# A change to a kernel

A Trainium2 kernel in raw Bass. Each change is traced through the code before it is run; then its result is given, and at the end why.

## The kernel

This version passes the check below. Parts that the changes do not touch are left out, as marked.

~~~python
from contextlib import ExitStack
import concourse.bass as bass
from concourse import mybir
P = 128
ALU = mybir.AluOpType
ACT = mybir.ActivationFunctionType
AX = mybir.AxisListType
F32 = mybir.dt.float32
F16 = mybir.dt.float16
BF16 = mybir.dt.bfloat16
I16 = mybir.dt.int16
I32 = mybir.dt.int32
LN_EPS = 1e-5
AMAX_FLOOR = 1e-8
W_LEVELS = 127.0
# ... lines 16 to 19 left out
def flamingo_kernel(nc, x, ctx_kv, seg, g_xattn, g_ffn, w_q, w_kv, w_o, w_in, b_in, w_out, b_out, out):
    NB, LQ, D = x.shape
    LKV = ctx_kv.shape[1]
    F = w_in.shape[1]
    H, HD = 16, D // 16
    KW = 4
    U = LKV + KW - 1
    C = D // P
    FC = F // P
    TB = LQ // P
    NT = NB * TB
    NP = NT // 2
    NG = NT // 4
    GT = 4 * P
    SCALE = float(HD) ** -0.5
    with ExitStack() as ctx:
        def sem(name):
            return ctx.enter_context(nc.semaphore(name))
        base = (nc.sbuf_base + 63) // 64 * 64
        size = {F32: 4, I32: 4, F16: 2, BF16: 2, I16: 2}
        class Region:
            def __init__(self, start, length):
                self.at, self.end = start, start + length
            def put(self, name, shape, dt):
                n = size[dt]
                for d in shape[1:]:
                    n *= d
                off = (self.at + 31) // 32 * 32
                self.at = off + n
                assert self.at <= self.end, (name, self.at - self.end)
                return nc.alloc_sbuf_tensor_at(name, shape, dt, offset=off)
        HID = FC * GT * 4 * NG
# ... lines 52 to 56 left out
        a_r = Region(base, HID - XN2T)
        x2_r = Region(base + HID - XN2T, XN2T)
        pre_r = Region(base + HID - XN2T, XN2T)
# ... lines 60 to 65 left out
        win8 = keep_r.put("win8", [P, C, F], F16)
        wout8 = keep_r.put("wout8", [P, FC, D], F16)
        ident = keep_r.put("ident", [P, P], F32)
# ... lines 69 to 76 left out
        amax_wout = keep_r.put("amax_wout", [P, FC], F32)
        sc_win = keep_r.put("sc_win", [P, FC], F32)
        sc_wout = keep_r.put("sc_wout", [P, FC], F32)
        rel_wout = keep_r.put("rel_wout", [P, FC], F32)
        top_wout = keep_r.put("top_wout", [P, 3], F32)
# ... lines 82 to 86 left out
        consts = keep_r.put("consts", [P, 16], F32)
        ones = keep_r.put("ones", [P, P], F32)
        diag = keep_r.put("diag", [P, P], F32)
        onehot = a_r.put("onehot", [U, KW, NT * P], BF16)
        kvtab = a_r.put("kvtab", [U, NB, 2, 2 * D], F16)
        wqT = a_r.put("wqT", [P, C, D], F32)
        woT = a_r.put("woT", [P, C, D], F32)
# ... lines 94 to 116 stand in the diff
        wout_ld = pre2_r.put("wout_ld", [P, FC, D], F32)
        w_i16 = pre2_r.put("w_i16", [P, FC, D], I16)
        win_f16 = pre2_r.put("win_f16", [P, FC, D], F16)
        seg_t = keep_r.put("seg_t", [P, NT], I32)
        seg_f = keep_r.put("seg_f", [P, NT], F32)
        jo = keep_r.put("jo", [U, KW], F32)
        kvp = keep_r.put("kvp", [U, 4, NB], F32)
# ... lines 124 to 132 left out
        bank23 = ctx.enter_context(nc.psum_tensor("bank23", [P, 1024], F32))
        bank45 = ctx.enter_context(nc.psum_tensor("bank45", [P, 1024], F32))
        bank67 = ctx.enter_context(nc.psum_tensor("bank67", [P, 1024], F32))
# ... lines 136 to 142 stand in the diff
        s_small, s_gate = sem("bin_loaded"), sem("gates_bout_loaded")
        s_ident0, s_ident, s_jo = sem("ident_zeroed"), sem("ident_ready"), sem("jo_ready")
        s_const = sem("consts_ready")
# ... lines 146 to 148 left out
        s_wqTp, s_wqT, s_woTp, s_woT = sem("wqT_in_psum"), sem("wqT_ready"), sem("woT_in_psum"), sem("woT_ready")
        s_kv, s_kvscale, s_kvhi, s_kvlo = sem("kv_in_psum"), sem("kv_scales"), sem("kv_hi_ready"), sem("kv_lo_ready")
        s_oh, s_neg = sem("onehot_ready"), sem("neg_ready")
        s_winTp, s_winq, s_w8p, s_w8 = sem("winT_in_psum"), sem("win_quantised"), sem("win8_in_psum"), sem("win8_ready")
        s_wout8, s_rel = sem("wout8_ready"), sem("wout_row_ratio")
# ... lines 154 to 162 stand in the diff
        s_kp, s_prod, s_red = sem("k_in_psum"), sem("qk_products"), sem("scores_summed")
        s_masked, s_smax, s_shift = sem("scores_masked"), sem("score_max"), sem("scores_shifted")
        s_exp, s_ssum, s_srec, s_p = sem("exp_ready"), sem("exp_sum"), sem("exp_sum_inv"), sem("probs_ready")
        s_vp, s_vc2 = sem("v_in_psum"), sem("v_copied")
        s_pv, s_pv2, s_o = sem("pv_products"), sem("pv_halves"), sem("o_tile_ready")
        s_oTp, s_oT, s_yp, s_x1 = sem("oT_in_psum"), sem("oT_ready"), sem("attn_out_in_psum"), sem("x1_ready")
        s_xn2, s_xn2Tp, s_xn2T = sem("xn2_ready"), sem("xn2T_in_psum"), sem("xn2T_ready")
# ... lines 170 to 177 left out
        s_wrow, s_wall = sem("wout_amax_diagonal"), sem("wout_amax_in_psum")
# ... lines 179 to 181 left out
        s_hused, s_acc, s_ys = sem("hidden_chunk_used"), sem("out_in_psum"), sem("out_scaled")
        s_base, s_out = sem("residual_stored"), sem("last_group_ready")
        s_stored = [sem("stored_even"), sem("stored_odd")]
# ... lines 185 to 191 stand in the diff
            return f - sum(a < f for a in ON_ACT)
        def first(u, n):
            return not isinstance(u, int) or u >= n
# ... lines 195 to 218 left out
        def _(pool):
# ... lines 220 to 230 left out
            def inv_std1(b):
                at = slice(b * TB, (b + 1) * TB)
                if b == 0:
                    pool.wait_ge(s_mv1, 1)
                    pool.tensor_tensor(ve1[:, at], mv1[:, at, 1], consts[:, 0:TB], ALU.add).then_inc(s_ve1, 1)
                else:
                    pool.wait_ge(s_ssq1, 2 * b)
                    pool.tensor_scalar(ve1[:, at], ssq1[:, at], 1.0 / D, LN_EPS, ALU.mult, ALU.add).then_inc(s_ve1, 1)
                pool.wait_ge(s_ve1, b + 1)
                pool.tensor_tensor(rstd1[:, at], ve1[:, at], consts[:, TB:2 * TB], ALU.pow).then_inc(s_rstd1, 1)
            def inv_std2(u, k):
                pool.wait_ge(s_mv, u + 1)
# ... lines 243 to 276 stand in the diff
                v = xres[:, 4 * g:4 * g + 4, :]
                pool.wait_ge(s_xq, min(g + 3, NG + 1))
                pool.tensor_tensor(v, v, bout[:].unsqueeze(1).broadcast_to([P, 4, D]), ALU.add).then_inc(s_x1b, 1)
            pool.wait_ge(s_base, 16 * (NG - 1))
            for g in range(NG - 1):
                b, t0 = g * 4 // TB, g * 4 % TB
                pool.wait_ge(s_ys, 4 * g + 4)
                pool.dma_start(out_d[b, :, t0:t0 + 4, :], y[g % 2][:], accum_op=ALU.add).then_inc(s_stored[g % 2], 16)
        @block.scalar
        def _(act):
# ... lines 287 to 294 left out
            def copy(dst, src):
                return act.activation(dst, src, ACT.Copy)
            def hold(i):
                if not isinstance(i, int):
                    act.sem_inc(s_pace[1], 1)
            act.wait_ge(s_ctxTp, 1)
# ... lines 301 to 309 stand in the diff
                act.wait_ge(s_winsc, hf + 1)
                for f in range(hf * FC // 2, (hf + 1) * FC // 2):
                    at = f % (FC // 2) * D
                    ins = act.activation(w_i16[:, f, :], wide[hf][:, at:at + D], ACT.Copy, scale=sc_win[:, f:f + 1])
                ins.then_inc(s_winq, 1)
                act.wait_ge(s_winq, 2 * hf + 1)
                fs = slice(hf * FC // 2, (hf + 1) * FC // 2)
                copy(win_f16[:, fs, :], w_i16[:, fs, :]).then_inc(s_winq, 1)
            def norm2(u, k):
                if first(u, 2):
                    act.wait_ge(s_xn2Tp, u - 1)
                    act.wait_ge(s_xmax, u - 1)
                act.wait_ge(s_nb, u + 1)
                for t in range(2 if u < NP - 1 else 1):
                    ins = act.activation(xn2[k][:, t, :], xres[:, 2 * u + t, :], ACT.Identity,
                                         bias=nbias[k][:, t:t + 1], scale=rstd[k][:, t:t + 1])
                ins.then_inc(s_xn2, 1)
            def evac_oT(u, k):
# ... lines 328 to 344 stand in the diff
                copy(xn2T[:, u // 2, :, k * 2 * P:(k + 1) * 2 * P], ps_t.rearrange("p (c n) -> p c n", c=C)).then_inc(s_xn2T, 1)
            def evac_xT(u, k):
                act.wait_ge(s_xTp, u + 1)
                if first(u, 2):
                    act.wait_ge(s_qp, u - 1)
                copy(xT[k][:].rearrange("p c n -> p (c n)"), ps_t).then_inc(s_xT, 1)
            def evac_q(u, k):
                act.wait_ge(s_qp, u + 1)
                if first(u, 2):
                    act.wait_ge(s_prod, 2 * u - 2)
                act.wait_ge(s_rstd1, u // (TB // 2) + 1)
                for t in range(2):
# ... lines 357 to 362 stand in the diff
                if n:
                    act.wait_ge(s_ssq1, n)
                at = slice(b * TB + half * (TB // 2), b * TB + (half + 1) * (TB // 2))
                for t in range(at.start, at.stop):
                    ins = act.activation(unread[0][:, t % (TB // 2), :], xres[:, t, :], ACT.Copy, accum_out=sum1[:, t:t + 1])
                ins.then_inc(s_sum1, 1)
                act.wait_ge(s_sum1, n + 1)
                act.activation(nmean1[:, at], sum1[:, at], ACT.Copy, scale=-1.0 / D).then_inc(s_nmean1, 1)
                act.wait_ge(s_nmean1, n + 1)
                for t in range(at.start, at.stop):
# ... lines 373 to 402 stand in the diff
            kv_high(0)
            kv_high(1)
# ... lines 405 to 426 stand in the diff
            def gelu(g, k):
                for f in range(FC):
                    act.wait_ge(s_z, g * FC + f + 1)
                    hold(g)
                    bank = wide[f // 2 % 4][:, (f % 2) * 512:(f % 2) * 512 + GT]
                    act.activation(hidden[:, g, f, :], bank, ACT.Gelu, bias=bin_[:, f:f + 1],
                                   scale=zscale[:, f:f + 1]).then_inc(s_h, 1)
# ... lines 434 to 475 left out
        def _(pe):
# ... lines 477 to 490 left out
            def weight_T(dst, ld, landed, n, done):
                pe.wait_ge(landed, n)
                for r in range(C):
                    for c in range(C):
                        mm = pe.transpose(dst[:, c * D + r * P:c * D + (r + 1) * P], ld[:, r, c * P:(c + 1) * P], ident[:])
                mm.then_inc(done, 1)
            pe.wait_ge(s_ctxT, 2)
            pe.wait_ge(s_wkvT, 1)
            def project_kv(b):
                t, c0 = kv_ap[b]
                for c in range(C):
                    mm = pe.matmul(t[0:U, c0:c0 + 2 * D], ctxT[:, c, b * U:(b + 1) * U], wkvT[:, c, :],
                                   start=(c == 0), stop=(c == C - 1))
# ... lines 504 to 521 stand in the diff
                b = u // (TB // 2)
                for off in range(KW):
                    for part in range(2):
                        mm = pe.matmul(dst[:, off * D:(off + 1) * D],
                                       onehot[:, off, bass.ds(tile * P, P)], kvtab[:, b, part, col:col + D],
                                       start=(part == 0), stop=(part == 1))
                mm.then_inc(done, 1)
            def gather_k(u, t):
                n = 2 * u + t
                if first(n, 1):
                    pe.wait_ge(s_prod, n)
                gather(ps_k, 0, u, t, s_kp)
            def gather_v(u, t):
                n = 2 * u + t
                if first(n, 1):
                    pe.wait_ge(s_vc2, n)
                gather(ps_v, D, u, t, s_vp)
            def project(dst, src, w, done):
                for t in range(2):
                    for c in range(C):
                        mm = pe.matmul(dst[:, t * D:(t + 1) * D], src[:, c, t * P:(t + 1) * P], w[:, c, :],
                                       start=(c == 0), stop=(c == C - 1))
                mm.then_inc(done, 1)
            def attn_out(u, k):
                pe.wait_ge(s_oT, u + 1)
# ... lines 547 to 568 stand in the diff
                    for c in range(C):
                        mm = pe.transpose(ps_t[:, c * 2 * P + t * P:c * 2 * P + (t + 1) * P],
                                          xres[:, 2 * u + t, c * P:(c + 1) * P], ident[:])
                mm.then_inc(s_xTp, 1)
            def queries(u, k):
                pe.wait_ge(s_xT, u + 1)
                if first(u, 1):
                    pe.wait_ge(s_q, u)
# ... lines 577 to 598 stand in the diff
                        fc = hf * (FC // 2) + f
                        mm = pe.transpose(wide[hf][:, f * D + c * P:f * D + (c + 1) * P], win_ld[:, c, fc * P:(fc + 1) * P], ident[:])
                mm.then_inc(s_winTp, 1)
            def win_back(hf):
                pe.wait_ge(s_winq, 2 * hf + 2)
                w8p = bank67[:, hf * 512:(hf + 1) * 512].bitcast(F16).rearrange("p (c f) -> p c f", c=C)
                for f in range(FC // 2):
                    for c in range(C):
                        mm = pe.transpose(w8p[:, c, f * P:(f + 1) * P], win_f16[:, hf * (FC // 2) + f, c * P:(c + 1) * P], ident16[:])
                mm.then_inc(s_w8p, 1)
            transpose_x(0, 0)
            weight_T(ps_y, wo_ld, s_wo, 16, s_woTp)
            pe.wait_ge(s_wqT, 1)
            queries(0, 0)
            pe.wait_ge(s_woT, 1)
# ... lines 614 to 653 stand in the diff
            def expand(g, k):
                if first(g, 1):
                    pe.wait_ge(s_xq, g + 2)
                for f in range(FC):
                    if isinstance(g, int) and g == 0 and f % (FC // 2) == 0:
                        pe.wait_ge(s_w8, 2 * f // FC + 1)
# ... lines 660 to 705 left out
        def _(dve):
            chain = [0]
            def link(ins):
                chain[0] += 1
                ins.then_inc(s_vc, 1)
                dve.wait_ge(s_vc, chain[0])
# ... lines 712 to 725 left out
            def stats2(u, k):
                dve.wait_ge(s_x1, u + 1)
                for t in range(2):
                    ins = dve.bn_stats(bn2[k][:, t, :], xres[:, 2 * u + t, :])
                ins.then_inc(s_bn2, 1)
            def aggregate(u, k):
                dve.wait_ge(s_bn2, u + 1)
                if u >= 2:
                    dve.wait_ge(s_nb, u - 1)
                for t in range(2):
                    ins = dve.bn_aggr(mv[k][:, t, :], bn2[k][:, t, :])
                ins.then_inc(s_mv, 1)
            def norm_bias(u, k):
                dve.wait_ge(s_rstd, u + 1)
                if u >= 2:
                    dve.wait_ge(s_xn2, u - 1)
                for t in range(2):
                    ins = dve.tensor_scalar(nbias[k][:, t:t + 1], mv[k][:, t, 0:1], rstd[k][:, t:t + 1], -1.0, ALU.mult, ALU.mult)
                ins.then_inc(s_nb, 1)
            def centre_wq():
# ... lines 746 to 750 left out
                ins.then_inc(s_wqc, 1)
            def qk(u, k, t):
                n = 2 * u + t
                dve.wait_ge(s_q, u + 1)
                dve.wait_ge(s_kp, n + 1)
                dve.tensor_tensor(prod[t][:], ps_k[:].rearrange("p (o d) -> p o d", o=KW),
                                  q[k][:, t, :].unsqueeze(1).broadcast_to([P, KW, D]), ALU.mult).then_inc(s_prod, 1)
# ... lines 758 to 780 stand in the diff
            def probs(u, k):
# ... lines 782 to 788 stand in the diff
                dve.wait_ge(s_p, NP)
                dve.tensor_tensor(prod[1][:].rearrange("p o (h d) -> p (o h) d", h=H), ps_v[:].rearrange("p (n d) -> p n d", d=HD),
                                  pr[k][:, 1].rearrange("p o h -> p (o h)").unsqueeze(2).broadcast_to([P, KW * H, HD]),
                                  ALU.mult).then_inc(s_lastpv, 1)
                dve.wait_ge(s_lastpv, 1)
                dve.wait_ge(s_oTp, u - 1)
                dve.tensor_reduce(o[k][:, 1, :], prod[1][:].rearrange("p o d -> p d o"), AX.X, ALU.add).then_inc(s_olast, 1)
            def residual(u, k):
                xv = xres[:, bass.ds(2 * u, 2), :].rearrange("p t d -> p (t d)")
                dve.wait_ge(s_yp, u + 1)
                hold(u)
                dve.scalar_tensor_tensor(out=xv, in0=ps_y, scalar=tanhs[:, 0:1], in1=xv, op0=ALU.mult,
                                         op1=ALU.add).then_inc(s_x1, 1)
            def largest(u, k):
                dve.wait_ge(s_xn2, u + 1)
# ... lines 804 to 859 stand in the diff
                dve.scalar_tensor_tensor(out=kvtab[:, b, 1, :], in0=t[0:U, c0:c0 + 2 * D], scalar=kvp[:, 2, b:b + 1],
                                         in1=kvtab[:, b, 0, :], op0=ALU.mult, op1=ALU.subtract).then_inc(s_kvlo, 1)
            def win_amax(hf):
                v = slice(hf * FC // 2, (hf + 1) * FC // 2)
                dve.wait_ge(s_winTp, hf + 1)
                link(dve.tensor_reduce(amax_win[:, v], wide[hf][:].rearrange("p (f d) -> p f d", f=FC // 2), AX.X, ALU.max,
                                       apply_absolute_value=True))
            def win_levels(hf):
                v = slice(hf * FC // 2, (hf + 1) * FC // 2)
                link(dve.tensor_scalar(amax_win[:, v], amax_win[:, v], AMAX_FLOOR, None, ALU.max))
                link(dve.reciprocal(sc_win[:, v], amax_win[:, v]))
                dve.tensor_scalar(sc_win[:, v], sc_win[:, v], W_LEVELS, None, ALU.mult).then_inc(s_winsc, 1)
            dve.wait_ge(s_wkvTp, 1)
# ... lines 873 to 881 stand in the diff
            dve.wait_ge(s_segt, 16)
            link(dve.tensor_scalar(seg_f[:], seg_t[:], 0.0, None, ALU.max))
            for off in range(KW):
# ... lines 885 to 933 stand in the diff
            win_amax(1)
            norm_bias(NP - 1, 1)
            dve.wait_ge(s_nb, NP)
            dve.wait_ge(s_xn2Tp, NP - 2)
            dve.tensor_scalar(xn2[1][:, 1, :], xres[:, 2 * NP - 1, :], rstd[1][:, 1:2], nbias[1][:, 1:2], ALU.mult,
                              ALU.add).then_inc(s_xn2b, 1)
# ... lines 940 to 1058 left out
~~~

## The check

Each version is built for the chip and then run in the instruction-level simulator with its race detector on. The run must end, and the outputs must be finite and agree with the reference within bounds. A version can fail by a data race, a semaphore race, a deadlock, NaN or inf, wrong values, a read of memory that it has not written, or a refusal by the build. The simulator fills memory that was never written with NaN and refuses most reads of bytes that still belong to an earlier tile.

## Change 1, to the kernel above

~~~diff
--- before.py
+++ after.py
@@ -94,23 +94,25 @@
         def pair(name, shape, dt=F32):
             return [a_r.put(f"{name}{i}", shape, dt) for i in range(2)]
         xT, q = pair("xT", [P, C, 2 * P]), pair("q", [P, 2, D])
-        prod, vsel = pair("prod", [P, KW, D]), pair("vsel", [P, KW, D])
+        prod = pair("prod", [P, KW, D])
+        vsel = [a_r.put(f"vsel{i}", [P, KW, D], F32) for i in range(4)]
         o, oT, xn2 = pair("o", [P, 2, D]), pair("oT", [P, C, 2 * P]), pair("xn2", [P, 2, D])
-        s, e, pr = pair("s", [P, 2, KW, H]), pair("e", [P, 2, KW, H]), pair("pr", [P, 2, KW, H])
+        pr = pair("pr", [P, 2, KW, H])
         smax, ssum, srec = pair("smax", [P, 2, H]), pair("ssum", [P, 2, H]), pair("srec", [P, 2, H])
         bn1 = a_r.put("bn1", [P, TB, 6], F32)
         mv1, ve1, rstd1 = a_r.put("mv1", [P, NT, 2], F32), a_r.put("ve1", [P, NT], F32), a_r.put("rstd1", [P, NT], F32)
         sum1, nmean1, ssq1 = a_r.put("sum1", [P, NT], F32), a_r.put("nmean1", [P, NT], F32), a_r.put("ssq1", [P, NT], F32)
-        unread = [a_r.put(f"unread{i}", [P, TB // 2, D], BF16) for i in range(2)]
         bn2 = pair("bn2_", [P, 2, 6])
-        mv, ve, rstd, nbias = pair("mv", [P, 2, 2]), pair("ve", [P, 2]), pair("rstd", [P, 2]), pair("nbias", [P, 2])
+        mv, rstd, nbias = pair("mv", [P, 2, 2]), pair("rstd", [P, 2]), pair("nbias", [P, 2])
         wq_mean = a_r.put("wq_mean", [P, C], F32)
         ctxT = a_r.put("ctxT", [P, C, NB * U], F32)
         wkvT = pre2_r.put("wkvT", [P, C, 2 * D], F32)
         seg_i = pre_r.put("seg_i", [U, NB * LQ], I32)
-        seg_b = pre_r.put("seg_b", [U, NB * LQ], BF16)
+        late_r = Region(pre_r.at, TB * D * 2)
+        unread = [late_r.put(f"unread{i}", [P, TB // 2, D], BF16) for i in range(2)]
         wkv_ld = pre_r.put("wkv_ld", [P, 2 * C, D], F32)
         ctx_ld = pre_r.put("ctx_ld", [U, NB, D], F32)
+        seg_b = pre_r.put("seg_b", [U, NB * LQ], BF16)
         wq_ld = pre2_r.put("wq_ld", [P, C, D], F32)
         wo_ld = pre2_r.put("wo_ld", [P, C, D], F32)
         win_ld = pre2_r.put("win_ld", [P, C, F], F32)
@@ -136,7 +138,8 @@
         wide = [bank01, bank23, bank45, bank67]
         ps_k, ps_v = bank01, bank23
         ps_t, ps_q = bank45[:, 0:512], bank45[:, 512:1024]
-        ps_o, ps_y = bank67[:, 0:512], bank67[:, 512:1024]
+        ps_w, ps_y = bank67[:, 0:512], bank67[:, 512:1024]
+        sc = [bank67[:, k * 2 * KW * H:(k + 1) * 2 * KW * H].rearrange("p (t o h) -> p t o h", t=2, o=KW) for k in range(2)]
         s_x = [sem(f"x_loaded{b}") for b in range(NB)]
         s_ctx, s_wkv, s_segb, s_segt = sem("ctx_loaded"), sem("wkv_loaded"), [sem(f"segb_loaded{b}") for b in range(NB)], sem("segt_loaded")
         s_wq, s_wo, s_win, s_wout = sem("wq_loaded"), sem("wo_loaded"), sem("win_loaded"), sem("wout_loaded")
@@ -154,9 +157,10 @@
         s_tanh = sem("tanh_ready")
         s_vc = sem("vector_setup_chain")
         s_bn1, s_mv1, s_ve1, s_rstd1 = sem("stats1_parts"), sem("mean_var1_ready"), sem("var1_eps_ready"), sem("rstd1_ready")
+        s_bn2 = sem("stats2_parts")
         s_sum1, s_nmean1, s_ssq1 = sem("x_sums"), sem("x_minus_means"), sem("x_square_sums")
-        s_bn2 = sem("stats2_parts")
-        s_mv, s_ve, s_rstd, s_nb = sem("mean_var_ready"), sem("var_eps_ready"), sem("rstd_ready"), sem("norm_bias_ready")
+        s_segc = sem("segments_clamped")
+        s_mv, s_rstd, s_nb = sem("mean_var_ready"), sem("rstd_ready"), sem("norm_bias_ready")
         s_wqc = sem("wq_centred")
         s_xTp, s_xT = sem("xT_in_psum"), sem("xT_ready")
         s_qp, s_q = sem("q_in_psum"), sem("q_ready")
@@ -185,7 +189,8 @@
         s_last = [sem("last_half0_stored"), sem("last_half1_stored")]
         x_d = x.rearrange("b (p t) d -> b p t d", p=P)
         out_d = out.rearrange("b (p t) d -> b p t d", p=P)
-        kv_ap = [((bank23, bank67)[b // 2], b % 2 * 512) for b in range(NB)]
+        kv_ap = [(bank23, 0), (bank23, 512), (bank67, 512), (bank67, 512)]
+        kv_scaled = (1, 1, 2, 3)
         ON_ACT = (3, FC - 1)
         BIN_AT = NB * U
         def by_dve(f):
@@ -243,34 +248,40 @@
                 if u >= 2:
                     pool.wait_ge(s_nb, u - 1)
                     pool.wait_ge(s_xn2, u - 1)
-                pool.tensor_tensor(ve[k][:], mv[k][:, :, 1], consts[:, 0:2], ALU.add).then_inc(s_ve, 1)
-                pool.wait_ge(s_ve, u + 1)
-                pool.tensor_tensor(rstd[k][:], ve[k][:], consts[:, TB:TB + 2], ALU.pow).then_inc(s_rstd, 1)
+                pool.tensor_scalar(rstd[k][:], mv[k][:, :, 1], LN_EPS, -0.5, ALU.add, ALU.pow).then_inc(s_rstd, 1)
             def weigh_v(u, k, t):
                 n = 2 * u + t
-                v3 = vsel[t][:].rearrange("p o (h d) -> p (o h) d", h=H)
+                v = vsel[n % 4]
+                v3 = v[:].rearrange("p o (h d) -> p (o h) d", h=H)
                 pool.wait_ge(s_vc2, n + 1)
                 pool.wait_ge(s_p, u + 1)
                 pool.tensor_tensor(v3, v3, pr[k][:, t].rearrange("p o h -> p (o h)").unsqueeze(2).broadcast_to([P, KW * H, HD]),
                                    ALU.mult).then_inc(s_pv, 1)
                 pool.wait_ge(s_pv, n + 1)
-                pool.tensor_tensor(vsel[t][:, 0:2, :], vsel[t][:, 0:2, :], vsel[t][:, 2:4, :], ALU.add).then_inc(s_pv2, 1)
+                pool.tensor_tensor(v[:, 0:2, :], v[:, 0:2, :], v[:, 2:4, :], ALU.add).then_inc(s_pv2, 1)
                 pool.wait_ge(s_pv2, n + 1)
                 if first(u, 2):
                     pool.wait_ge(s_oTp, u - 1)
-                pool.tensor_tensor(o[k][:, t, :], vsel[t][:, 0, :], vsel[t][:, 1, :], ALU.add).then_inc(s_o, 1)
+                pool.tensor_tensor(o[k][:, t, :], v[:, 0, :], v[:, 1, :], ALU.add).then_inc(s_o, 1)
+            def clamp_seg(b):
+                pool.wait_ge(s_segb[b], 16)
+                pool.tensor_scalar(seg_b[:, b * LQ:(b + 1) * LQ].rearrange("u (t p) -> u t p", t=TB),
+                                   seg_i[:, b * LQ:(b + 1) * LQ].rearrange("u (p t) -> u t p", t=TB),
+                                   float(U - 1), 0.0, ALU.min, ALU.max).then_inc(s_segc, 1)
             def step(i, k):
+                if 2 <= i < NP + 2:
+                    weigh_v(i - 2, k, 0)
                 if 4 <= i < NP + 4:
                     inv_std2(i - 4, k)
-                if 2 <= i < NP + 2:
-                    weigh_v(i - 2, k, 0)
-                    if i < NP + 1:
-                        weigh_v(i - 2, k, 1)
+                if 2 <= i < NP + 1:
+                    weigh_v(i - 2, k, 1)
             pool.wait_ge(s_const, 3)
             inv_std1(0)
-            for i in range(NP + 4):
-                if i in (4, 6, 8):
-                    inv_std1(i // 2 - 1)
+            for b in range(1, NB):
+                clamp_seg(b)
+            for i in range(2, NP + 4):
+                if i in (4, 7, 10):
+                    inv_std1(i // 3)
                 step(i, i % 2)
             pool.wait_ge(s_bias, 1)
             for g in range(NG):
@@ -301,9 +312,9 @@
             copy(ctxT[:], bank67[:].rearrange("p (c n) -> p c n", c=C)[:, :, 0:NB * U]).then_inc(s_ctxT, 1)
             copy(bin_[:], bank67[:, BIN_AT:BIN_AT + FC]).then_inc(s_ctxT, 1)
             act.wait_ge(s_wqTp, 1)
-            copy(wqT[:].rearrange("p c d -> p (c d)"), ps_o).then_inc(s_wqT, 1)
+            copy(wqT[:].rearrange("p c d -> p (c d)"), ps_w).then_inc(s_wqT, 1)
             def kv_high(b):
-                act.wait_ge(s_kvscale, b // 2 + 1)
+                act.wait_ge(s_kvscale, kv_scaled[b])
                 t, c0 = kv_ap[b]
                 act.activation(kvtab[:, b, 0, :], t[0:U, c0:c0 + 2 * D], ACT.Copy, scale=kvp[:, 2, b:b + 1]).then_inc(s_kvhi, 1)
             def round_win(hf):
@@ -328,17 +339,16 @@
                 act.wait_ge(s_oTp, u + 1)
                 if first(u, 2):
                     act.wait_ge(s_yp, u - 1)
-                copy(oT[k][:].rearrange("p c n -> p (c n)"), ps_o).then_inc(s_oT, 1)
+                copy(oT[k][:].rearrange("p c n -> p (c n)"), ps_t).then_inc(s_oT, 1)
             def copy_v(u, t):
                 n = 2 * u + t
                 act.wait_ge(s_vp, n + 1)
-                if first(n, 2):
-                    act.wait_ge(s_o, n - 1)
-                copy(vsel[t][:].rearrange("p o d -> p (o d)"), ps_v[:]).then_inc(s_vc2, 1)
+                if first(n, 4):
+                    act.wait_ge(s_o, n - 3)
+                copy(vsel[n % 4][:].rearrange("p o d -> p (o d)"), ps_v[:]).then_inc(s_vc2, 1)
             def exp(u, k):
                 act.wait_ge(s_shift, u + 1)
-                act.activation(e[k][:].rearrange("p t o h -> p (t o h)"), s[k][:].rearrange("p t o h -> p (t o h)"),
-                               ACT.Exp, scale=SCALE).then_inc(s_exp, 1)
+                act.activation(sc[k], sc[k], ACT.Exp, scale=SCALE).then_inc(s_exp, 1)
             def evac_xn2T(u, k):
                 act.wait_ge(s_xn2Tp, u + 1)
                 hold(u)
@@ -357,6 +367,10 @@
                     ins = act.activation(q[k][:, t, :], ps_q[:, t * D:(t + 1) * D], ACT.Copy,
                                          scale=rstd1[:, 2 * u + t:2 * u + t + 1])
                 ins.then_inc(s_q, 1)
+            def keep_win8(hf):
+                act.wait_ge(s_w8p, hf + 1)
+                copy(win8[:, :, hf * F // 2:(hf + 1) * F // 2],
+                     bank67[:, hf * 512:(hf + 1) * 512].bitcast(F16).rearrange("p (c f) -> p c f", c=C)).then_inc(s_w8, 1)
             def stats1(b, half):
                 n = 2 * (b - 1) + half
                 act.wait_ge(s_x[b], 16)
@@ -373,30 +387,24 @@
                     ins = act.activation(unread[1][:, t % (TB // 2), :], xres[:, t, :], ACT.Square, bias=nmean1[:, t:t + 1],
                                          accum_out=ssq1[:, t:t + 1])
                 ins.then_inc(s_ssq1, 1)
-            def keep_win8(hf):
-                act.wait_ge(s_w8p, hf + 1)
-                copy(win8[:, :, hf * F // 2:(hf + 1) * F // 2],
-                     bank67[:, hf * 512:(hf + 1) * 512].bitcast(F16).rearrange("p (c f) -> p c f", c=C)).then_inc(s_w8, 1)
             def step(i, k):
                 on = lambda lag: lag <= i < NP + lag
-                if i == NP + 1:
-                    copy_v(i - 2, 0)
                 if on(2):
                     exp(i - 2, k)
-                if on(2) and i < NP + 1:
-                    copy_v(i - 2, 0)
+                if on(0):
+                    evac_xT(i, k)
+                if on(1):
+                    copy_v(i - 1, 0)
+                if on(6):
+                    evac_xn2T(i - 6, k)
                 if on(5):
-                    evac_xn2T(i - 5, 1 - k)
+                    norm2(i - 5, 1 - k)
+                if on(0):
+                    evac_q(i, k)
                 if on(3):
                     evac_oT(i - 3, 1 - k)
-                if on(2) and i < NP + 1:
-                    copy_v(i - 2, 1)
-                if on(0):
-                    evac_xT(i, k)
-                if on(4):
-                    norm2(i - 4, k)
-                if on(0):
-                    evac_q(i, k)
+                if on(1) and i < NP:
+                    copy_v(i - 1, 1)
             evac_xT(0, 0)
             act.wait_ge(s_woTp, 1)
             copy(woT[:].rearrange("p c d -> p (c d)"), ps_y).then_inc(s_woT, 1)
@@ -405,22 +413,29 @@
             evac_q(0, 0)
             act.wait_ge(s_gate, 48)
             act.activation(tanhs[:], gates[:], ACT.Tanh).then_inc(s_tanh, 1)
+            kv_high(2)
             step(1, 1)
-            kv_high(2)
+            stats1(1, 0)
             kv_high(3)
-            for i in range(2, NP + 2):
-                if 2 <= i < 2 * NB:
-                    stats1(i // 2, i % 2)
+            for i in range(2, NP + 1):
                 step(i, i % 2)
+                if i in (2, 4, 5, 7, 8):
+                    stats1((i + 1) // 3 if i > 2 else 1, 0 if i in (4, 7) else 1)
+            exp(NP - 1, 1)
+            evac_xn2T(NP - 5, 1)
+            norm2(NP - 4, 0)
+            evac_oT(NP - 2, 0)
+            evac_xn2T(NP - 4, 0)
+            norm2(NP - 3, 1)
             evac_oT(NP - 1, 1)
+            round_win(0)
             evac_xn2T(NP - 3, 1)
             norm2(NP - 2, 0)
-            round_win(0)
+            keep_win8(0)
             norm2(NP - 1, 1)
             evac_xn2T(NP - 2, 0)
-            keep_win8(0)
+            round_win(1)
             evac_xn2T(NP - 1, 1)
-            round_win(1)
             keep_win8(1)
             act.wait_ge(s_qxs, 1)
             act.activation(qx[:, 6:7], consts[:, 0:1], ACT.Gelu)
@@ -504,18 +519,17 @@
                 mm.then_inc(s_kv, 1)
             project_kv(0)
             project_kv(1)
-            weight_T(ps_o, wq_ld, s_wqc, 1, s_wqTp)
-            def transpose_o(u, k):
+            weight_T(ps_w, wq_ld, s_wqc, 1, s_wqTp)
+            def transpose_o(u, k, free):
                 if u < NP - 1:
                     pe.wait_ge(s_o, 2 * u + 2)
                 else:
                     pe.wait_ge(s_o, 2 * u + 1)
                     pe.wait_ge(s_olast, 1)
-                if first(u, 1):
-                    pe.wait_ge(s_oT, u)
+                pe.wait_ge(*free)
                 for t in range(2):
                     for c in range(C):
-                        mm = pe.transpose(ps_o[:, c * 2 * P + t * P:c * 2 * P + (t + 1) * P], o[k][:, t, c * P:(c + 1) * P], ident[:])
+                        mm = pe.transpose(ps_t[:, c * 2 * P + t * P:c * 2 * P + (t + 1) * P], o[k][:, t, c * P:(c + 1) * P], ident[:])
                 mm.then_inc(s_oTp, 1)
             def gather(dst, col, u, t, done):
                 tile = 2 * u + t
@@ -547,22 +561,19 @@
                 if first(u, 1):
                     pe.wait_ge(s_x1, u)
                 project(ps_y, oT[k], woT, s_yp)
-            def transpose_xn2(u, k):
+            def transpose_xn2(u, k, free):
                 pe.wait_ge(s_xn2, u + 1)
                 if u == NP - 1:
                     pe.wait_ge(s_xn2b, 1)
-                if isinstance(u, int) and u + 5 > NP:
-                    pe.wait_ge(s_xn2T, u)
-                else:
-                    pe.wait_ge(s_xT, u + 5)
+                pe.wait_ge(*free)
                 for t in range(2):
                     for c in range(C):
                         mm = pe.transpose(ps_t[:, c * 2 * P + t * P:c * 2 * P + (t + 1) * P], xn2[k][:, t, c * P:(c + 1) * P], ident[:])
                 mm.then_inc(s_xn2Tp, 1)
             def transpose_x(u, k):
                 pe.wait_ge(s_x[u // (TB // 2)], 16)
-                if first(u, 5):
-                    pe.wait_ge(s_xn2T, u - 4)
+                if u >= 4:
+                    pe.wait_ge(s_oT, u - 3)
                 elif u:
                     pe.wait_ge(s_xT, u)
                 for t in range(2):
@@ -577,22 +588,23 @@
                 project(ps_q, xT[k], wqT, s_qp)
             def step(i, k):
                 on = lambda lag: lag <= i < NP + lag
-                if on(2):
-                    gather_v(i - 2, 0)
-                if on(5):
-                    transpose_xn2(i - 5, 1 - k)
-                if on(3):
-                    transpose_o(i - 3, 1 - k)
-                if on(2):
-                    gather_v(i - 2, 1)
+                if on(0):
+                    transpose_x(i, k)
+                if on(1):
+                    gather_k(i - 1, 0)
+                    gather_v(i - 1, 0)
+                if on(6):
+                    transpose_xn2(i - 6, k, (s_xT, i + 1) if on(0) else (s_oT, i - 3))
+                if on(0):
+                    queries(i, k)
                 if on(1):
                     gather_k(i - 1, 1)
                 if on(3):
+                    transpose_o(i - 3, 1 - k, (s_xn2T, i - 5) if on(6) else (s_xT, i + 1))
+                if on(1):
+                    gather_v(i - 1, 1)
+                if on(3):
                     attn_out(i - 3, 1 - k)
-                if on(0):
-                    transpose_x(i, k)
-                    gather_k(i, 0)
-                    queries(i, k)
             def win_T(hf):
                 for f in range(FC // 2):
                     for c in range(C):
@@ -614,40 +626,39 @@
             project_kv(2)
             pe.wait_ge(s_oh, 1)
             pe.wait_ge(s_kvlo, 2)
-            gather_k(0, 0)
+            step(1, 1)
+            pe.wait_ge(s_kvlo, 3)
             project_kv(3)
-            step(1, 1)
             def spread(psum, ready, done):
                 pe.wait_ge(ready, 1)
                 pe.matmul(psum, ones[:], diag[:], start=True, stop=True).then_inc(done, 1)
-            pe.wait_ge(s_const, 3)
-            spread(ps_v[:, 0:P], s_wrow, s_wall)
-            pe.wait_ge(s_rel, 1)
             step(2, 0)
             pe.wait_ge(s_kvlo, NB)
             for i in range(3, NP + 1):
-                if 4 <= i <= NB + 1:
-                    pe.wait_ge(s_oh, i - 2)
+                if i % (TB // 2) == 1:
+                    pe.wait_ge(s_oh, i // (TB // 2) + 1)
                 step(i, i % 2)
-            gather_v(NP - 1, 0)
-            transpose_xn2(NP - 4, 0)
-            gather_v(NP - 1, 1)
+            pe.wait_ge(s_const, 3)
+            pe.wait_ge(s_q, NP)
+            spread(ps_q[:, 0:P], s_wrow, s_wall)
+            transpose_xn2(NP - 5, 1, (s_oT, NP - 2))
+            transpose_o(NP - 2, 0, (s_xn2T, NP - 4))
             pe.wait_ge(s_win, 16)
             pe.wait_ge(s_prod, 2 * NP)
             win_T(0)
-            transpose_o(NP - 2, 0)
             attn_out(NP - 2, 0)
-            transpose_o(NP - 1, 1)
+            transpose_xn2(NP - 4, 0, (s_oT, NP - 1))
+            transpose_o(NP - 1, 1, (s_xn2T, NP - 3))
             attn_out(NP - 1, 1)
-            transpose_xn2(NP - 3, 1)
+            transpose_xn2(NP - 3, 1, (s_oT, NP))
             pe.wait_ge(s_lastpv, 1)
             win_T(1)
-            transpose_xn2(NP - 2, 0)
-            pe.wait_ge(s_oT, NP)
+            transpose_xn2(NP - 2, 0, (s_xn2T, NP - 2))
+            pe.wait_ge(s_p, NP)
             win_back(0)
-            transpose_xn2(NP - 1, 1)
+            transpose_xn2(NP - 1, 1, (s_xn2T, NP - 1))
             pe.wait_ge(s_x1, NP)
-            pe.wait_ge(s_q, NP)
+            pe.wait_ge(s_rel, 1)
             spread(ps_q[:, 0:P], s_xall, s_qxr)
             win_back(1)
             pe.wait_ge(s_xn2T, NP)
@@ -758,23 +769,23 @@
             def qk_sum(u, k, t):
                 n = 2 * u + t
                 dve.wait_ge(s_prod, n + 1)
-                dve.tensor_reduce(s[k][:, t].rearrange("p o h -> p (o h)"),
+                dve.tensor_reduce(sc[k][:, t].rearrange("p o h -> p (o h)"),
                                   prod[t][:].rearrange("p o (h d) -> p (o h) d", h=H), AX.X, ALU.add).then_inc(s_red, 1)
             def mask(u, k):
-                s3 = s[k][:].rearrange("p t o h -> p (t o) h")
+                s3 = sc[k].rearrange("p t o h -> p (t o) h")
                 dve.wait_ge(s_red, 2 * u + 2)
                 dve.tensor_tensor(s3, s3, neg[:, bass.ds(2 * u, 2), :].rearrange("p t o -> p (t o)").unsqueeze(2)
                                   .broadcast_to([P, 2 * KW, H]), ALU.add).then_inc(s_masked, 1)
             def score_max(u, k):
                 dve.wait_ge(s_masked, u + 1)
-                dve.tensor_reduce(smax[k][:], s[k][:].rearrange("p t o h -> p t h o"), AX.X, ALU.max).then_inc(s_smax, 1)
+                dve.tensor_reduce(smax[k][:], sc[k].rearrange("p t o h -> p t h o"), AX.X, ALU.max).then_inc(s_smax, 1)
             def shift(u, k):
                 dve.wait_ge(s_smax, u + 1)
-                dve.tensor_tensor(s[k][:], s[k][:], smax[k][:].unsqueeze(2).broadcast_to([P, 2, KW, H]),
+                dve.tensor_tensor(sc[k], sc[k], smax[k][:].unsqueeze(2).broadcast_to([P, 2, KW, H]),
                                   ALU.subtract).then_inc(s_shift, 1)
             def exp_sum(u, k):
                 dve.wait_ge(s_exp, u + 1)
-                dve.tensor_reduce(ssum[k][:], e[k][:].rearrange("p t o h -> p t h o"), AX.X, ALU.add).then_inc(s_ssum, 1)
+                dve.tensor_reduce(ssum[k][:], sc[k].rearrange("p t o h -> p t h o"), AX.X, ALU.add).then_inc(s_ssum, 1)
             def inv_sum(u, k):
                 dve.wait_ge(s_ssum, u + 1)
                 dve.reciprocal(srec[k][:], ssum[k][:]).then_inc(s_srec, 1)
@@ -782,7 +793,7 @@
                 dve.wait_ge(s_srec, u + 1)
                 if first(u, 2):
                     dve.wait_ge(s_pv, 2 * u - 2)
-                dve.tensor_tensor(pr[k][:], e[k][:], srec[k][:].unsqueeze(2).broadcast_to([P, 2, KW, H]),
+                dve.tensor_tensor(pr[k][:], sc[k], srec[k][:].unsqueeze(2).broadcast_to([P, 2, KW, H]),
                                   ALU.mult).then_inc(s_p, 1)
             def weigh_last(u, k):
                 dve.wait_ge(s_vp, 2 * NP)
@@ -804,56 +815,60 @@
                 hold(u)
                 dve.tensor_reduce(xmax[:, bass.ds(u, 1)], xn2[k][:].rearrange("p t d -> p (t d)"), AX.X, ALU.max,
                                   apply_absolute_value=True).then_inc(s_xmax, 1)
-            def step(i, k):
-                on = lambda lag: not isinstance(i, int) or lag <= i < NP + lag
+            def softmax_end(u, k):
+                exp_sum(u, k)
+                inv_sum(u, k)
+                probs(u, k)
+            def step(i, k, between=None):
+                on = lambda lag: lag <= i < NP + lag
+                if on(1):
+                    qk(i - 1, 1 - k, 0)
+                if on(5):
+                    norm_bias(i - 5, 1 - k)
+                if on(2):
+                    softmax_end(i - 2, k)
+                if on(1):
+                    qk_sum(i - 1, 1 - k, 0)
+                if between is not None:
+                    between()
                 if on(4):
+                    residual(i - 4, k)
                     stats2(i - 4, k)
-                if on(2):
-                    exp_sum(i - 2, k)
+                if on(1):
+                    qk(i - 1, 1 - k, 1)
                 if on(4):
                     aggregate(i - 4, k)
-                if on(2):
-                    inv_sum(i - 2, k)
-                    probs(i - 2, k)
                 if on(1):
-                    qk(i - 1, 1 - k, 0)
-                if on(4):
-                    norm_bias(i - 4, k)
-                if on(1):
-                    qk_sum(i - 1, 1 - k, 0)
-                    qk(i - 1, 1 - k, 1)
                     qk_sum(i - 1, 1 - k, 1)
-                if i == NP + 1:
-                    weigh_last(i - 2, k)
                 if on(5):
                     largest(i - 5, 1 - k)
                 if on(1):
                     mask(i - 1, 1 - k)
-                if on(3):
-                    residual(i - 3, 1 - k)
-                if on(1):
                     score_max(i - 1, 1 - k)
                     shift(i - 1, 1 - k)
-            def clamp_seg(b):
-                dve.wait_ge(s_segb[b], 16)
-                link(dve.tensor_scalar(seg_b[:, b * LQ:(b + 1) * LQ].rearrange("u (t p) -> u t p", t=TB),
-                                       seg_i[:, b * LQ:(b + 1) * LQ].rearrange("u (p t) -> u t p", t=TB),
+            def clamp_first_seg():
+                dve.wait_ge(s_segb[0], 16)
+                link(dve.tensor_scalar(seg_b[:, 0:LQ].rearrange("u (t p) -> u t p", t=TB),
+                                       seg_i[:, 0:LQ].rearrange("u (p t) -> u t p", t=TB),
                                        float(U - 1), 0.0, ALU.min, ALU.max))
             def make_onehot(b):
+                if b:
+                    dve.wait_ge(s_segc, b)
                 for off in range(KW):
                     ins = dve.tensor_scalar(onehot[:, off, b * LQ:(b + 1) * LQ], seg_b[:, b * LQ:(b + 1) * LQ],
                                             jo[:, off:off + 1], kvp[:, 3, b:b + 1], ALU.is_equal, ALU.mult)
                 ins.then_inc(s_oh, 1)
-            def kv_scales(b):
-                v = slice(b, b + 2)
-                dve.wait_ge(s_kv, b + 2)
-                link(dve.tensor_reduce(kvp[:, 0, v], kv_ap[b][0][0:U, :].rearrange("u (b n) -> u b n", b=2), AX.X, ALU.max,
+            def kv_scales(b, n):
+                v = slice(b, b + n)
+                t, c0 = kv_ap[b]
+                dve.wait_ge(s_kv, b + n)
+                link(dve.tensor_reduce(kvp[:, 0, v], t[0:U, c0:c0 + n * 512].rearrange("u (b n) -> u b n", b=n), AX.X, ALU.max,
                                        apply_absolute_value=True))
                 link(dve.tensor_scalar(kvp[:, 0, v], kvp[:, 0, v], 2.0 ** -96, None, ALU.max))
                 link(dve.tensor_scalar(kvp[:, 1, v].bitcast(I32), kvp[:, 0, v].bitcast(I32), POW2_BITS, None, ALU.bitwise_and))
                 link(dve.tensor_scalar(kvp[:, 3, v], kvp[:, 1, v], 1.0 / HALF_TOP, None, ALU.mult))
                 dve.reciprocal(kvp[:, 2, v], kvp[:, 3, v]).then_inc(s_kvscale, 1)
-                dve.wait_ge(s_kvscale, b // 2 + 1)
+                dve.wait_ge(s_kvscale, kv_scaled[b])
             def kv_low(b):
                 dve.wait_ge(s_kvhi, b + 1)
                 t, c0 = kv_ap[b]
@@ -873,9 +888,9 @@
             dve.tensor_copy(wkvT[:].rearrange("p c e -> p (c e)"), bank45[:]).then_inc(s_wkvT, 1)
             centre_wq()
             dve.wait_ge(s_jo, 1)
-            clamp_seg(0)
+            clamp_first_seg()
             stats1(0)
-            kv_scales(0)
+            kv_scales(0, 2)
             make_onehot(0)
             kv_low(0)
             kv_low(1)
@@ -885,49 +900,52 @@
                 ins = dve.tensor_scalar(neg[:, :, off], seg_f[:], float(off), NEG, ALU.is_lt, ALU.mult)
             ins.then_inc(s_neg, 1)
             dve.wait_ge(s_neg, 1)
-            step(1, 1)
-            kv_scales(2)
+            kv_scales(2, 1)
+            step(1, 1, between=lambda: kv_low(2))
+            kv_scales(3, 1)
+            step(2, 0, between=lambda: kv_low(3))
+            make_onehot(1)
+            dve.wait_ge(s_tanh, 1)
             def top_of(psum, ready, out):
                 dve.wait_ge(ready, 1)
                 link(dve.tensor_reduce(out, psum, AX.X, ALU.max))
-            dve.wait_ge(s_wout, 16)
-            dve.wait_ge(s_ident, 2)
-            link(dve.tensor_reduce(amax_wout[:], wout_ld[:], AX.X, ALU.max, apply_absolute_value=True))
-            link(dve.tensor_scalar(amax_wout[:], amax_wout[:], AMAX_FLOOR, None, ALU.max))
-            link(dve.tensor_reduce(top_wout[:, 0:1], amax_wout[:], AX.X, ALU.max))
-            dve.tensor_scalar(diag[:], ident[:], top_wout[:, 0:1], None, ALU.mult).then_inc(s_wrow, 1)
-            link(dve.reciprocal(sc_wout[:], amax_wout[:]))
-            link(dve.tensor_scalar(sc_wout[:], sc_wout[:], W_LEVELS, None, ALU.mult))
-            top_of(ps_v[:, 0:P], s_wall, top_wout[:, 1:2])
+            def wout_amax(hf):
+                v = slice(hf * FC // 2, (hf + 1) * FC // 2)
+                dve.wait_ge(s_wout, 16)
+                link(dve.tensor_reduce(amax_wout[:, v], wout_ld[:, v, :], AX.X, ALU.max, apply_absolute_value=True))
+            def wout_levels():
+                dve.wait_ge(s_ident, 2)
+                link(dve.tensor_scalar(amax_wout[:], amax_wout[:], AMAX_FLOOR, None, ALU.max))
+                link(dve.tensor_reduce(top_wout[:, 0:1], amax_wout[:], AX.X, ALU.max))
+                dve.tensor_scalar(diag[:], ident[:], top_wout[:, 0:1], None, ALU.mult).then_inc(s_wrow, 1)
+                link(dve.reciprocal(sc_wout[:], amax_wout[:]))
+                link(dve.tensor_scalar(sc_wout[:], sc_wout[:], W_LEVELS, None, ALU.mult))
+            for i in range(3, NP + 1):
+                step(i, i % 2)
+                if i in (6, 10):
+                    make_onehot(i // 3)
+                if i in (NP - 3, NP - 2):
+                    wout_amax(i - NP + 3)
+                if i == NP - 1:
+                    wout_levels()
+            norm_bias(NP - 4, 0)
+            softmax_end(NP - 1, 1)
+            residual(NP - 3, 1)
+            stats2(NP - 3, 1)
+            aggregate(NP - 3, 1)
+            weigh_last(NP - 1, 1)
+            top_of(ps_q[:, 0:P], s_wall, top_wout[:, 1:2])
             link(dve.reciprocal(top_wout[:, 2:3], top_wout[:, 1:2]))
             dve.tensor_scalar(rel_wout[:], amax_wout[:], top_wout[:, 2:3], None, ALU.mult).then_inc(s_rel, 1)
-            step(2, 0)
-            kv_low(2)
-            kv_low(3)
-            clamp_seg(1)
-            make_onehot(1)
-            dve.wait_ge(s_tanh, 1)
-            step(3, 1)
-            for i in range(4, NP + 1):
-                step(i, i % 2)
-                if i <= NB + 1:
-                    clamp_seg(i - 2)
-                    make_onehot(i - 2)
-            stats2(NP - 3, 1)
-            exp_sum(NP - 1, 1)
-            aggregate(NP - 3, 1)
-            inv_sum(NP - 1, 1)
-            probs(NP - 1, 1)
-            norm_bias(NP - 3, 1)
-            weigh_last(NP - 1, 1)
             largest(NP - 4, 0)
             residual(NP - 2, 0)
             stats2(NP - 2, 0)
             aggregate(NP - 2, 0)
+            norm_bias(NP - 3, 1)
             win_amax(0)
             win_levels(0)
+            largest(NP - 3, 1)
             norm_bias(NP - 2, 0)
-            largest(NP - 3, 1)
             residual(NP - 1, 1)
             stats2(NP - 1, 1)
             aggregate(NP - 1, 1)
~~~

### Trace

1. Hunks in order.
- Allocation: `vsel` goes to four buffers; `s`, `e`, `ve` go; `unread` moves over `wkv_ld`; `seg_b` moves.
- PSUM: `ps_o` becomes `ps_w` (bank 6, setup only); scores `sc[k]` take 128 columns each of bank 6.
- Semaphores: `s_segc` added, `s_ve` dropped. `kv_ap`: batches 2 and 3 both use bank 7; `kv_scaled` added.
- Pool: one-instruction `inv_std2`, `vsel[n % 4]`, `clamp_seg`, `inv_std1` at i in (4, 7, 10).
- Scalar: `kv_high` counts, `evac_oT` from `ps_t`, `copy_v` lag 1, in-place `exp`, new step order, new `stats1` calls, new tail.
- Tensor: `transpose_o` into `ps_t` with a `free` wait, new step order and tail, `spread` in `ps_q`.
- Vector: scores in `sc`, `softmax_end`, one-batch `kv_scales`, moved `make_onehot`, split wout work.

2. Sizes. The old loop `2 <= i < 2 * NB` with `stats1(i // 2, i % 2)` covers b = 1..3 and both halves, and the new `kv_ap` has four entries, so NB is 4. LQ is not printed; with TB = 8 (NP = 16) batch 1 starts at unit 4, which suits the tensor engine's onehot wait at i = 5. The half-batch argument below does not need that value.

3. Bank 6 under `sc`. The Trainium skill's PSUM page makes two engines in one bank and quadrant a collision even at different columns. Can `exp` on `sc[k]` meet Vector work on `sc[1-k]`? After `shift(i-2)` ends step i-1, Vector step i runs `qk(i-1, 1-k, 0)` (bank01), `norm_bias` (SBUF), then `exp_sum`, which waits `s_exp >= i-1`. `qk_sum(i-1)` follows it. Scalar starts only at `s_shift >= i-1`. The two alternate.

4. Who else uses bank 6? The wqT copy reads it before `s_wqT`, which precedes queries(0), `s_q`, and so the first `qk_sum`. At the end, `win_back(0)` writes it after `pe.wait_ge(s_p, NP)`, which covers the last read by `probs`. Each Vector instruction on `sc` has its other tensor input in SBUF (`neg`, `smax`, `srec`), so the operands are legal.

5. Bank 7. `project_kv(2)` follows `s_woT`; `project_kv(3)` follows `s_kvlo >= 3`; the first `attn_out`, at step 3, follows `s_kvlo >= NB`. `kv_scales(2,1)` increments `s_kvscale` to 2 and `(3,1)` to 3, equal to `kv_scaled`. Counts agree.

6. `ps_t` is now shared by x, xn2 and o. In step i: `transpose_x(i)` waits `s_oT >= i-3` (o of unit i-4, transposed in step i-1). `transpose_xn2(i-6)` waits `s_xT >= i+1`, and `transpose_o(i-3)` waits `s_xn2T >= i-5`, unit i-6. At i = 6: 3, 7, 1. Tail: xn2 NP-5 waits `s_oT` NP-2, o NP-2 waits `s_xn2T` NP-4, xn2 NP-4 waits `s_oT` NP-1. Each names the user immediately before.

7. `vsel` with four slots: `copy_v` of n = 4 waits `s_o >= 1`, the last read of slot 0. It runs in Scalar step 3, while `s_o` 1 comes from Pool step 2, which needs `s_p` 1 from Vector step 2. No cycle appears there.

8. `stats1` calls by hand. Before the loop: `stats1(1, 0)`. In the loop: `stats1((i + 1) // 3 if i > 2 else 1, 0 if i in (4, 7) else 1)`.
- i = 2: (1, 1).
- i = 4: 5 // 3 = 1, half 0, so (1, 0) again.
- i = 5: 6 // 3 = 2, half 1: (2, 1).
- i = 7: 8 // 3 = 2, half 0: (2, 0).
- i = 8: 9 // 3 = 3, half 1: (3, 1).
(3, 0) is never called. Is it perhaps done elsewhere? The Vector side prints `stats1(0)` only, and Pool's `inv_std1(b)` for b > 0 reads `ssq1`, whose printed writer is this function.

9. Counts in the repeated call at i = 4. n = 2*(1-1)+0 = 0, so there is no `s_ssq1` wait. `s_sum1` is already 2 from the earlier two calls. The activations rewrite `sum1` for the first half of batch 1 through `accum_out`, then `act.wait_ge(s_sum1, n + 1)` asks for 1 and passes at once. The next activation reads `sum1[:, at]` while those writes may be in flight. The same happens with `s_nmean1 >= 1` before the Square activations read `nmean1`. Does engine order cover it? The Trainium skill's VectorE page reports a ScalarE accumulator output used as the next op's `scale` operand read stale without a semaphore. Queue order therefore does not order this read.

10. Across engines. Pool's `inv_std1(1)` waits only `s_ssq1 >= 2`, met after i = 2, and reads `ssq1` of all of batch 1. Scalar's i = 4 call rewrites half of those cells. Does any edge hold that write behind the Pool read? At Scalar step 4, `evac_q(4)` waits `s_rstd1 >= 4 // (TB // 2) + 1`, which for TB = 8 is 2, so Pool's read of batch 1 has ended before `stats1` follows `step(4)`. This cross-engine suspicion closes for TB = 8. The race inside Scalar in step 9 stands.

11. Later calls. At i = 5, (2, 1) has n = 3: `s_ssq1` is 3, passes, and `s_sum1` reaches 4 as asked. `s_ssq1` becomes 4, so Pool's `inv_std1(2)`, which waits 4, may read batch 2's first half. That half is written only after Scalar's step 7: another unordered pair, or never-written bytes. At i = 7, n = 2 asks for `s_sum1 >= 3` when it is already 4, repeating the race. At i = 8, n = 5 finds `s_ssq1 >= 5`. Six increments are made in all, so Pool's wait for 6 passes and it reads batch 3's unwritten first half. The counts cause no deadlock.

12. `unread` over `wkv_ld`: its first write comes after step(1, 1), which needs K gathered from kvtab and hence wkvT already made from `wkv_ld`. `seg_b` for b > 0 is written by Pool and read after `dve.wait_ge(s_segc, b)`. Batch 0 is written by Vector through `link`. Nothing fails here.

13. Ranking. The index expression repeats batch 1 half 0 and skips batch 3 half 0. First met is the Scalar read of `sum1` (and `nmean1`) behind an already satisfied wait at i = 4, an unordered write and read on every schedule. Next is Pool's early read of batch 2's squares. Last is the certain read of never-written `ssq1` for batch 3. The forecast is a data race, with an uninitialised read as the alternative.

Verdict before the run: it fails with a data race (chance of passing: 2 in 100).

### Result

The version was refused by the build.

~~~text
AssertionError: tensor_scalar on nc.gpsimd: op0=add and op1=pow must each be one of bypass, add, subtract, mult, max, min, is_equal, is_gt, is_ge, is_le, is_lt, the Pool engine's TENSOR_SCALAR op set (neuron-cc: NCC_IXCG966 "Instruction engine check failed (Pool)"; a bit-vector op pair is a Vector-engine-only form there, NCC_IBIR766). not_equal and the bit-vector ops run on nc.vector.tensor_scalar; divide, pow, mod and abs_max on neither engine's tensor_scalar
  line 223, in flamingo_kernel: @block.gpsimd
  line 285, in _: step(i, i % 2)
  line 275, in step: inv_std2(i - 4, k)
  line 251, in inv_std2: pool.tensor_scalar(rstd[k][:], mv[k][:, :, 1], LN_EPS, -0.5, ALU.add, ALU.pow).then_inc(s_rstd, 1)
~~~

## Trying a fix

The message refuses the one-instruction `inv_std2`: its `pool.tensor_scalar` has `ALU.add` and `ALU.pow`, and `pow` is outside Pool's tensor_scalar set. Step 1 lists this line without testing it. Moving it to Vector would not help, since the message bars `pow` there too. The old pair of Pool `tensor_tensor` instructions used `pow` legally, with a semaphore between. A repair has to supply that pair and its semaphore; `rstd[k]` can hold the sum, being guarded already by `s_nb` and `s_xn2`, so `ve` stays dropped. `clamp_seg` uses only `min` and `max`, which are allowed. The refusal also hides the separate slip of step 8: `(i + 1) // 3` repeats batch 1's half 0 and skips batch 3's. `i // 3 + 1` gives 1, 2, 2, 3, 3 at 2, 4, 5, 7, 8.

~~~diff
--- before.py
+++ after.py
@@ -161,5 +161,5 @@
         s_sum1, s_nmean1, s_ssq1 = sem("x_sums"), sem("x_minus_means"), sem("x_square_sums")
         s_segc = sem("segments_clamped")
-        s_mv, s_rstd, s_nb = sem("mean_var_ready"), sem("rstd_ready"), sem("norm_bias_ready")
+        s_mv, s_ve, s_rstd, s_nb = sem("mean_var_ready"), sem("var_eps_ready"), sem("rstd_ready"), sem("norm_bias_ready")
         s_wqc = sem("wq_centred")
         s_xTp, s_xT = sem("xT_in_psum"), sem("xT_ready")
@@ -249,5 +249,7 @@
                     pool.wait_ge(s_nb, u - 1)
                     pool.wait_ge(s_xn2, u - 1)
-                pool.tensor_scalar(rstd[k][:], mv[k][:, :, 1], LN_EPS, -0.5, ALU.add, ALU.pow).then_inc(s_rstd, 1)
+                pool.tensor_tensor(rstd[k][:], mv[k][:, :, 1], consts[:, 0:2], ALU.add).then_inc(s_ve, 1)
+                pool.wait_ge(s_ve, u + 1)
+                pool.tensor_tensor(rstd[k][:], rstd[k][:], consts[:, TB:TB + 2], ALU.pow).then_inc(s_rstd, 1)
             def weigh_v(u, k, t):
                 n = 2 * u + t
@@ -421,5 +423,5 @@
                 step(i, i % 2)
                 if i in (2, 4, 5, 7, 8):
-                    stats1((i + 1) // 3 if i > 2 else 1, 0 if i in (4, 7) else 1)
+                    stats1(i // 3 + 1, 0 if i in (4, 7) else 1)
             exp(NP - 1, 1)
             evac_xn2T(NP - 5, 1)
~~~

Both Pool instructions take forms that the passing kernel used, and `s_ve` orders the sum before the power. Readers of `rstd` wait for `s_rstd` or what follows it, so none sees the sum. No SBUF is added, only one semaphore. `stats1` now runs with n from 0 to 5 once each, matching Pool's waits for 2, 4 and 6. The main risk is another fault in the large reordering, in left-out lines or the tail, that the refusal hid. Chance of passing: 80 in 100.

The patched version passed the check.

The run confirms that the build accepts the restored pair and that both patches together pass the check; the patched version was not run on a chip. It cures the refused instruction and gives up only the fusion and the dropped `s_ve`, keeping `ve` dropped. That a repair "has to supply that pair" is too strict: only the power has to leave `tensor_scalar`, and the sum may come from a form that Pool accepts, as in `inv_std1`. By the printed lines the sum could also stay in `mv[k][:, :, 1]`, since `norm_bias` reads only `mv[k][:, t, 0:1]`. Neither variant was run. The `stats1` edit mends steps 8 to 11 by the code, but no run tested it alone.

## Why change 1 failed

The build's message gives the deciding rule: each op of a Pool `tensor_scalar` has to belong to the set that this form accepts, whatever another form takes. Before the change, `inv_std2` kept inside the rule with two `tensor_tensor` instructions, which added into `ve` and took the power from constant columns, with `s_ve` between. The `stats1` slip breaks a second rule: a wait for a count that earlier increments have already reached does not order the new writes before the read that follows it.

On a chip. The build refuses this version, so no program exists and nothing reaches a chip.

The trace in hindsight. Step 1 noted "one-instruction `inv_std2`", but no later step tested it; step 4 checked operands only for the scores. The printed code gave a hint: `inv_std1` uses `tensor_scalar` only with `ALU.mult, ALU.add`, then switches to `tensor_tensor` with a constant column for `ALU.pow`. The hint alone does not prove the rule, but it marked the fused line for checking.

Step 13 ranked the `stats1` race first, although a build refusal precedes any simulated run, so its forecast and the verdict of a data race name the wrong failure. The counts in steps 8, 9 and 11 recount correctly: (1, 0) is called twice and (3, 0) never. Which report that fault would give was not run. In the patched version the calls, with the earlier `stats1(1, 0)`, cover both halves of batches 1 to 3 once each.

To carry over. When a change adds or alters a Pool `tensor_scalar`, as the fusion did here, check each op against the set that form accepts. An op that built in `tensor_tensor`, as `pow` did here, may be refused in `tensor_scalar`.
